# A change to a kernel

A Trainium2 kernel in raw Bass. Each change is traced through the code before it is run; then its result is given, and at the end why.

## The inputs

The reference program's inputs, by name, type and shape:

~~~text
x: float32 [12500, 128]
src: int32 [212500]
dst: int32 [212500]
edge_type_9: int32 [212500]
L0_gnn_W_msg: float32 [128, 128]
L0_gnn_b_msg: float32 [128]
L0_gnn_edge_embed: float32 [9, 128]
L0_gnn_W_ih: float32 [384, 128]
L0_gnn_W_hh: float32 [384, 128]
L0_gnn_b_ih: float32 [384]
L0_gnn_b_hh: float32 [384]
L1_gnn_eps: float32 []
L1_gnn_W1: float32 [128, 128]
L1_gnn_b1: float32 [128]
L1_gnn_gamma: float32 [128]
L1_gnn_beta: float32 [128]
L1_gnn_W2: float32 [128, 128]
L1_gnn_b2: float32 [128]
~~~

## The kernel

This version passes the check below. Parts that the changes do not touch are left out, as marked.

~~~python
from contextlib import ExitStack
import concourse.bass as bass
from concourse import mybir
N, F, E, TYPES = 12500, 128, 212500, 9
P = 128
BLOCKS = -(-N // P)
NPAD = BLOCKS * P
COLS = 1664
EPAD = COLS * P
TILES = EPAD // P
TPP = TILES // P
STEPS = E // P + BLOCKS
CH = 16
PAIRS = -(-STEPS // (2 * CH))
CHUNKS = 2 * PAIRS
STEPS_P = CHUNKS * CH
G = 4
GPC = CH // G
GROUPS = STEPS_P // G
TGROUPS = TILES // G
# ... lines 21 to 30 left out
SB = -(-STEPS_P // P)
SW = SB * P
RW = 136
PIECES, HALVES = 3, 2
TROWS = HALVES * PIECES * TYPES
# ... lines 36 to 51 left out
TURNS = BLOCKS // NG
# ... lines 53 to 67 left out
FIRST_C = [sum(SCHUNKS[:z]) for z in range(NPASS)]
TILES_BY = [sum(PASSES[:z + 1]) for z in range(NPASS)]
OV = FIRST_C[-1]
# ... lines 71 to 75 left out
ALLC = OV + FCH
SUMS = ALLC * CH
SS = -(-SUMS // P)
ROWS_D = SUMS * P
def pick_phases():
    turns = TURNS // 2
    plan, at = [(0, 1, None, 0, 0), (1, turns, None, 0, 0), (turns, turns + 1, None, 0, 0)], turns + 1
    for z in range(NPASS - 1):
        a = -(-(-(-(TILES_BY[z] + BLOCKS) // CH)) // 2)
        assert at <= a
        plan.append((at, a, None, 0, 0))
        s, n, rate = FIRST_C[z], SCHUNKS[z], SUM_RATE[z]
        plan.append((a, a + 1, s, rate, rate))
        full = n // rate
        plan.append((a + 1, a + full, s + rate, rate, rate))
        at = a + full
        if n % rate:
            plan.append((at, at + 1, s + full * rate, n % rate, rate))
# ... lines 94 to 105 stand in the diff
CF = {}
for _name, _width in (("ident", P), ("ones", P), ("before", P), ("iota", P), ("iota_p", 1), ("thr", NBK), ("node", NBK),
                      ("blk", NBK), ("step", SS), ("done", SS), ("lneps", 1), ("bneps", 1), ("pad", RW),
                      ("diag", DCOLS * NLO), ("own_hi", NHI), ("piece", 3)):
    CF[_name] = (sum(w for _, w in CF.values()), _width)
CF_W = sum(w for _, w in CF.values())
def build_gnn(nc, x, edges, dst_next, weights, bias_cols, embed, b_msg, b2, eps1, consts, out):
    f32, i32, bf16 = mybir.dt.float32, mybir.dt.int32, mybir.dt.bfloat16
    ALU, ACT, AX = mybir.AluOpType, mybir.ActivationFunctionType, mybir.AxisListType
    ds = bass.ds
    ctx = ExitStack()
    with ctx:
        ctx.enter_context(nc.allow_non_contiguous_dma(reason="small step tables"))
        ctx.enter_context(nc.allow_low_precision(reason="sums of indices into int32: exact below 2**24"))
        def sb(name, shape, dt=f32):
            return ctx.enter_context(nc.sbuf_tensor("sb_" + name, shape, dt))
        held = {}
        def S(name):
            if name not in held:
                held[name] = ctx.enter_context(nc.semaphore(name))
            return held[name]
        def wait(engine, name, value):
            if not isinstance(value, int) or value > 0:
                engine.wait_ge(S(name), value)
        def plain(engine):
            engine.sem_inc(S("passed"), 1)
# ... lines 132 to 138 stand in the diff
        x1_d = nc.dram_tensor("x_after_layer0", (NPAD, F), f32).ap()
        H = sb("H", [P, NPAD])
        Y = sb("Y", [P, NPAD + (G - 1) * P])
        ring = sb("ring", [P, 2 * CH, RW])
        oh = sb("oh", [P, 2, CH, P])
        stepE = sb("stepE", [P, 3 * SW])
        srcI, locE, typE = stepE[:, 0:TILES].bitcast(i32), stepE[:, SW:2 * SW], stepE[:, 2 * SW:3 * SW]
        iota_b = sb("iota_b", [P, 16], bf16)
        skeyE = sb("skeyE", [P, TILES], bf16)
# ... lines 148 to 155 stand in the diff
        rest_b = sb("rest_b", [P, P], bf16)
        zeros_b = sb("zeros_b", [P, 512], bf16)
        blk1h = sb("blk1h", [P, G, NBK * G], bf16)
# ... lines 159 to 161 left out
        emb_b = sb("emb_b", [TROWS, P], bf16)
        toh = sb("toh", [P, 2, (2 * CH + 1) * PIECES * TYPES], bf16)
        counts = sb("counts", [TROWS, 2, 512], bf16)
# ... lines 165 to 173 left out
        ps = ctx.enter_context(nc.psum_tensor("ps", [P, 8, 512], f32))
# ... lines 175 to 177 left out
        ident, ones_f, iota_f, iota_p = const("ident"), const("ones"), const("iota"), const("iota_p")
# ... lines 179 to 189 left out
        ringf = ring[:, :, :].rearrange("p a b -> p (a b)")
# ... lines 191 to 208 left out
        pick = [ohf[:, 2048 + k * 512:2048 + (k + 1) * 512] for k in range(4)]
# ... lines 210 to 212 left out
        def small(n, dt=f32):
            v = smalls[:, at[0]:at[0] + n]
            at[0] += n
            return v if dt is f32 else v.bitcast(dt)
        part_d = small(NBK)
        start_d = small(NBK)
        lo_i = small(NBK, i32)
        tile_end = small(TPP)
        first_d = small(NBK)
        bstep_d = small(SB)
# ... lines 223 to 232 stand in the diff
        sd = small(LNG)
        rstd = [small(LNG) for _ in range(2)]
        nbias = [small(LNG) for _ in range(2)]
        mvn = small(BLOCKS * 2)
        sdn, rstdn, nbn = small(BLOCKS), small(BLOCKS), small(BLOCKS)
        fin_mv = small(2)
        lastf = small(BLOCKS)
        possl = small(G, i32)
        paysl = small(G, i32)
# ... lines 242 to 244 left out
        def bank(k):
            return ps[:, k, :]
# ... lines 247 to 314 left out
        def _(sp):
# ... lines 316 to 332 left out
            sp.dma_start(bmsgb, b_msg.rearrange("(a f) -> a f", a=1).to_broadcast([TROWS, F])).then_inc(S("w_in"), 16)
            sp.dma_start(b2b[:, :], b2.rearrange("(a f) -> a f", a=1).to_broadcast([P, F])).then_inc(S("w_in"), 16)
            sp.dma_start(one_eps, eps1.to_broadcast([P, 1])).then_inc(S("w_in"), 16)
            sp.wait_ge(S("flag_set"), 1)
            unsorted = sp.value_load(flag[0:1, 0:1], min_val=0, max_val=1)
            with sp.If(unsorted == 0):
                sp.wait_ge(S("packed"), 1)
                sp.dma_start(packed_d.rearrange("(p a) b -> p (a b)", p=P), packed).then_inc(S("packed_out"), 16)
            sp.dma_start(table_d[NPAD:NPAD + 1, :], const("pad")[0:1, 0:F]).then_inc(S("tab_pad"), 16)
# ... lines 342 to 355 stand in the diff
                    sp.wait_ge(S("h_ready"), i + 1)
                    load_x(i + NBUF)
                if i == 1:
                    tables_out()
                if i == 2:
                    sp.wait_ge(S("packed_ready"), 1)
                    sp.dma_start(fldi[1][:, 0:TILES].rearrange("p (a e) -> p a e", e=P),
# ... lines 363 to 365 left out
                sp.dma_start(table_d[0:NPAD, :].rearrange("(b p) f -> p b f", p=P)[:, i * LNG:(i + 1) * LNG, :],
                             tabt[i % NBUF].rearrange("p (b f) -> p b f", f=F)).then_inc(S(f"tab_out{i % NBUF}"), 16)
# ... lines 368 to 370 left out
            def relay(j, r):
                m = j * RGROUPS + r
                sp.wait_ge(S(f"ring_dma{r}"), j * (G * 16) + G * 16)
                nc.sync.sem_inc(S("tiles_in"), 1)
                if not isinstance(m, int) or m >= LEAD:
# ... lines 376 to 382 stand in the diff
                relay(1, r)
            with sp.Fori(2, TGROUPS // RGROUPS) as j:
                for r in range(RGROUPS):
                    relay(j, r)
            def cell_in(i, k):
                sp.dma_start(cell_x[k].rearrange("p (b f) -> p b f", f=F), xv[:, ds(i * NG, NG), :]) \
# ... lines 389 to 402 left out
            x1_out(TURNS - 2)
            x1_out(TURNS - 1)
# ... lines 405 to 411 stand in the diff
            sp.wait_ge(S("src_tables"), 1)
            sp.dma_start(sumrow_d.rearrange("(s p) -> p s", p=P), boff_s).then_inc(S("row_out_s"), 16)
            sp.wait_ge(S("row_out_s"), 16)
            sp.dma_start(sumrow, sumrow_d.rearrange("(a s) -> a s", a=1)[:, 0:SUMS]).then_inc(S("steprow_in"), 16)
# ... lines 416 to 447 left out
            sp.wait_ge(S("picked"), GROUPS)
# ... lines 449 to 458 left out
            sp.wait_ge(S("sum_done"), OV * GPC)
# ... lines 460 to 462 left out
            def next_rows(j):
                for r in range(RSLOTS):
                    sp.wait_ge(S("sum_done"), ((j - 1) * RSLOTS + r + 3) * GPC + OV * GPC)
# ... lines 466 to 471 left out
            for r in range(FCH - FBODIES * RSLOTS):
                sp.wait_ge(S("sum_done"), ((FBODIES - 1) * RSLOTS + r + 3) * GPC + OV * GPC)
                rows_in(FBODIES * RSLOTS + r, r)
            for i in range(FIN):
                sp.wait_ge(S("out_ready"), -(-((i + 1) * FINW) // WIDE))
                sp.dma_start(ov[:, i * (BLOCKS // FIN):(i + 1) * (BLOCKS // FIN), :],
                             H[:, i * FINW:(i + 1) * FINW].rearrange("p (b f) -> p b f", f=F)).then_inc(S("out_done"), 16)
            sp.wait_ge(S("out_done"), FIN * 16)
        @block.gpsimd
        def _(pool):
# ... lines 482 to 497 left out
            pool.wait_ge(S("step_tables"), 1)
# ... lines 499 to 514 left out
            def cell_n(i, k):
                pool.wait_ge(S("zhn_ready"), i + 1)
                nc.gpsimd.tensor_tensor(hnbuf[k], hnbuf[k], nbuf[k], ALU.add).then_inc(S("hn_ready"), 1)
# ... lines 518 to 531 left out
            def key_onehots(c0, j, r):
                k = r % 2
                pool.wait_ge(S(f"rows_in{r}"), j * 16 + 16 + rows_used(r))
                pool.wait_ge(S("sum_done"), (c0 + r + 1 + OV) * GPC)
# ... lines 536 to 541 left out
        def _(act):
# ... lines 543 to 554 left out
            def keep_hT(i):
# ... lines 556 to 559 left out
                nc.scalar.copy(H[:, a + 512:a + LNW], bank(2 * k + 1)[:, 0:LNW - 512]).then_inc(S("hT_ready"), 1)
            def table_rows(i):
                act.wait_ge(S("m_ready"), i + 1)
                wait(act, f"tab_out{i % NBUF}", i // NBUF * 16)
                nc.scalar.copy(tabt[i % NBUF][:, 0:512], bank(4))
                nc.scalar.copy(tabt[i % NBUF][:, 512:LNW], bank(5)[:, 0:LNW - 512]).then_inc(S("tab_ready"), 1)
            deviation(0)
            for i in range(LN_TURNS + 2):
                if i < LN_TURNS:
                    norm0(i)
                if i + 1 < LN_TURNS:
                    deviation(i + 1)
# ... lines 572 to 578 stand in the diff
                if i >= 2:
                    table_rows(i - 2)
            act.wait_ge(S("hist_ps"), DPIECES)
            for f, (dst_t, total) in enumerate(((srcI, TILES), (locE, SW), (typE, SW))):
                for a in range(4):
                    w = min(512, total - a * 512)
                    act.wait_ge(S("fields_T"), f * 4 + a + 1)
                    nc.scalar.copy(dst_t[:, a * 512:a * 512 + w], bank((f % 2) * 4 + a)[:, 0:w]).then_inc(S("fields_moved"), 1)
# ... lines 587 to 593 left out
            def move_counts(n, k):
                act.wait_ge(S("counts_ps"), n + 1)
                wait(act, "agg_done", n - 1)
                nc.scalar.copy(counts[:, k, :], bank(5 + k)[0:TROWS, :]).then_inc(S("counts_moved"), 1)
            def clear_banks(n, g):
# ... lines 599 to 601 left out
                nc.scalar.copy(bank(1 + (g + 2) % G), zeros_b[:, :]).then_inc(S("agg_zero"), 1)
# ... lines 603 to 606 left out
            for g in range(G):
                nc.scalar.copy(bank(1 + g), zeros_b[:, :]).then_inc(S("agg_zero"), 1)
# ... lines 609 to 653 left out
            act.wait_ge(S("agg_added"), GROUPS)
            act.wait_ge(S("brz_set"), 1)
            def move_msg(i, k):
                act.wait_ge(S("msg_T"), i + 1)
                nc.scalar.copy(Y[:, ds(i * GW, GW)], bank(6 + k)[:, 0:GW]).then_inc(S("msg_moved"), 1)
# ... lines 659 to 685 left out
            def move_rows(j, r):
# ... lines 687 to 691 left out
                nc.scalar.copy(ring[:, r * G:(r + 1) * G, 0:F],
                               bank(r % GPC).rearrange("p (q f) -> p q f", f=F)).then_inc(S("row_moved"), 1)
                act.wait_ge(S("row_moved"), m + 1)
                clear_picks(r % GPC).then_inc(S("bank_clear"), 1)
            act.wait_ge(S("ring_tails"), 1)
            for g in range(GPC):
                clear_picks(g).then_inc(S("bank_clear"), 1)
# ... lines 699 to 703 left out
            def key_onehots(c0, j, r):
                k = r % 2
                act.wait_ge(S(f"rows_in{r}"), j * 16 + 16 + rows_used(r))
                act.wait_ge(S("sum_done"), (c0 + r + 1 + OV) * GPC)
# ... lines 708 to 710 left out
                act.wait_ge(S("key_dist"), c0 + r + 1)
                nc.scalar.activation(oh[:, k, OH_V + OH_P:CH, :], oh[:, k, OH_V + OH_P:CH, :], ACT.Relu,
                                     bias=ones_f[:, 0:1], scale=-1.0).then_inc(S("key_oh_a"), 1)
                for g in range(GPC):
                    act.wait_ge(S("bank_free"), (c0 + r + OV) * GPC + g + 1)
                    nc.scalar.copy(bank(r % 2 * GPC + g), zeros_b[:, :]).then_inc(S("bank_zero"), 1)
# ... lines 717 to 732 left out
        def _(dve):
            vs = nc.vector
            seq = [0]
            def link(ins):
                seq[0] += 1
                ins.then_inc(S("dve_seq"), 1)
                dve.wait_ge(S("dve_seq"), seq[0])
# ... lines 740 to 753 left out
            def norm_scale(i):
# ... lines 755 to 759 left out
                vs.scalar_tensor_tensor(out=nbias[k], in0=mvv[:, :, 0], scalar=-1.0, in1=rstd[k],
                                        op0=ALU.mult, op1=ALU.mult).then_inc(S("rstd_ready"), 1)
# ... lines 762 to 774 left out
            link(vs.tensor_copy(before_b[:, :], const("before")))
# ... lines 776 to 779 left out
            vs.tensor_reduce(vcol, viol, axis=AX.X, op=ALU.add).then_inc(S("viol_summed"), 1)
# ... lines 781 to 784 left out
            vs.tensor_reduce(part_d, tile_lt, axis=AX.X, op=ALU.add).then_inc(S("tiles_counted"), 1)
# ... lines 786 to 794 left out
            vs.tensor_tensor(packed, packed, raw_typ, ALU.bitwise_or).then_inc(S("packed"), 1)
# ... lines 796 to 801 left out
            with dve.If(unsorted != 0):
                vs.tensor_scalar(raw_dst, raw_dst, 7, None, ALU.logical_shift_right).then_inc(S("dst_blocks"), 1)
# ... lines 804 to 814 left out
                vs.tensor_scalar(lo_i, lo_i, 7, None, ALU.logical_shift_right).then_inc(S("starts_d"), 1)
                dve.wait_ge(S("starts_d"), 2)
                vs.tensor_tensor(first_d, lo_i, const("blk"), ALU.add).then_inc(S("starts_d"), 1)
                dve.wait_ge(S("starts_d"), 3)
                with dve.Fori(0, COLS // G) as n:
# ... lines 820 to 822 left out
                    vs.tensor_tensor(sort_mul, sort_ps, sort_1h, ALU.mult).then_inc(S("sort_mul"), 1)
# ... lines 824 to 828 left out
            def step_blocks(first, bstep, tmp):
                link(vs.tensor_tensor(tmp, const("step")[:, 0:SB].unsqueeze(2).to_broadcast([P, SB, BLOCKS - 1]),
                                      first[:, 1:BLOCKS].unsqueeze(1).to_broadcast([P, SB, BLOCKS - 1]), ALU.is_ge))
                link(vs.tensor_reduce(bstep, tmp, axis=AX.X, op=ALU.add))
            vs.memset(bank(6)[:, 0:NPASS * DW], 0.0)
            step_blocks(first_d, bstep_d, blktmp)
            vs.memset(tables_f[:, :], 0.0)
# ... lines 836 to 844 stand in the diff
            link(vs.tensor_tensor(tile_cmp, part_d[:, 1:BLOCKS].unsqueeze(1).to_broadcast([P, G, BLOCKS - 1]),
                                  tile_thr.unsqueeze(2).to_broadcast([P, G, BLOCKS - 1]), ALU.is_lt))
            link(vs.tensor_reduce(tiles_at, tile_cmp, axis=AX.X, op=ALU.add))
            link(vs.tensor_tensor(end_f, tile_thr, tiles_at, ALU.add))
            link(vs.tensor_scalar(end_i, end_f, float(G - 1), None, ALU.add))
# ... lines 850 to 858 stand in the diff
            link(vs.tensor_copy(emb_p, embb))
            vs.tensor_scalar(emb_b[:, :], emb_p, piece[:, 0:1], None, ALU.mult)
            link(vs.tensor_tensor(embb, embb, emb_p, ALU.subtract))
            link(vs.tensor_copy(emb_p, embb))
            link(vs.scalar_tensor_tensor(out=emb_b[:, :], in0=emb_p, scalar=piece[:, 1:2], in1=emb_b[:, :],
                                         op0=ALU.mult, op1=ALU.add))
            link(vs.tensor_tensor(embb, embb, emb_p, ALU.subtract))
            vs.scalar_tensor_tensor(out=emb_b[:, :], in0=embb, scalar=piece[:, 2:3], in1=emb_b[:, :],
                                    op0=ALU.mult, op1=ALU.add).then_inc(S("emb_set"), 1)
            vs.memset(toh[:, :, :].rearrange("p a c -> p (a c)"), 0.0)
            vs.tensor_scalar(one_eps, one_eps, 1.0, None, ALU.add)
            link(vs.tensor_tensor(brz, bcol[:, 0:2], bcol[:, 3:5], ALU.add))
            vs.tensor_copy(lastf[:, 2:3], brz[:, 0:1]).then_inc(S("brz_set"), 1)
            def digit_fields():
                dve.wait_ge(S("packed_in"), 16)
                link(vs.tensor_scalar(packed, fldi[1][:, 0:TILES], 28, None, ALU.logical_shift_right))
# ... lines 875 to 884 stand in the diff
                    digit_onehots(i - DIG_AT)
            for i in range(LN_TURNS - DIG_AT, DPIECES):
                digit_onehots(i)
            dve.wait_ge(S("hist_ps"), DPIECES)
            link(vs.tensor_tensor(digits[0:DROWS, 0:NPASS * DW].rearrange("p (z w) -> p z w", w=DW),
                                  bank(6)[0:DROWS, 0:NPASS * DW].rearrange("p (z w) -> p z w", w=DW),
                                  const("diag")[0:DROWS, :].unsqueeze(1).to_broadcast([DROWS, NPASS, DW]), ALU.mult))
# ... lines 892 to 896 left out
            vs.tensor_copy(SRC[:, 0:TILES], fldi[2][:, 0:TILES]).then_inc(S("field"), 1)
            dve.wait_ge(S("field"), 1)
            dve.wait_ge(S("step_tiles_in"), SB * 16)
# ... lines 900 to 902 left out
            vs.tensor_tensor(digits[0:DROWS, D_BLK:D_BLK + NPASS * DROWS].rearrange("p (z h l) -> p z h l", l=NLO, z=NPASS),
                             own.unsqueeze(2).to_broadcast([DROWS, NPASS, NHI, NLO]),
                             const("own_hi")[0:DROWS, :].unsqueeze(1).unsqueeze(3).to_broadcast([DROWS, NPASS, NHI, NLO]),
                             ALU.mult).then_inc(S("src_digits"), 1)
            link(vs.tensor_scalar(fldi[1], fldi[0], 4, 16383, ALU.logical_shift_right, ALU.bitwise_and))
            link(vs.tensor_tensor(v3(LOC), v3(fldi[1]), boff_f.unsqueeze(2).to_broadcast([P, SB, P]), ALU.subtract))
            nc.vector.sem_inc(S("field"), 1)
# ... lines 910 to 913 left out
            vs.tensor_copy(VAL, fldi[2]).then_inc(S("field"), 1)
# ... lines 915 to 933 left out
            def step_onehots(c, k):
# ... lines 935 to 938 left out
                vs.tensor_tensor(oh[:, k, :, :], locE[:, ds(c * CH, CH)].unsqueeze(2).to_broadcast([P, CH, P]),
                                 iota_ps.unsqueeze(1).to_broadcast([P, CH, P]), ALU.is_equal).then_inc(S("oh_ready"), 1)
# ... lines 941 to 948 left out
            regs = [dve.alloc_register(f"group_off{q}") for q in range(GPC)]
# ... lines 950 to 953 left out
            def layer0(j, k, ranks=True):
                c = j * 2 + k
                offs = group_offsets(c)
                for g in range(GPC):
                    n = c * GPC + g
                    if ranks:
# ... lines 960 to 965 left out
                        vs.tensor_reduce(posE[:, ds(n * G, G)], own_ranks, axis=AX.X, op=ALU.add)
                        block_sums(n + 1, (g + 1) % G)
                    if g == 2 and not (isinstance(c, int) and c == CHUNKS - 1):
                        step_onehots(c + 1, 1 - k)
                    if isinstance(n, int) and n == 0:
                        dve.wait_ge(S("y_zero"), 1)
                    dve.wait_ge(S("agg_done"), n + 1)
# ... lines 973 to 979 stand in the diff
            vs.tensor_copy(iota_ps, iota_f)
            vs.memset(ring[:, :, F:RW], 0.0).then_inc(S("ring_tails"), 1)
# ... lines 982 to 985 left out
            for z in range(NPASS):
                m = vs.tensor_scalar(lastrow[:, z * BLOCKS:(z + 1) * BLOCKS], firsts3[64:65, z, 1:NBK],
                                     float(FIRST_C[z] * CH - 2), 0.0, ALU.add, ALU.max)
# ... lines 989 to 998 left out
            def sum_blocks():
                tmp = digits.bitcast(bf16)[:, 0:SS * (BLOCKS - 1)].rearrange("p (s b) -> p s b", s=SS)
                vs.tensor_scalar(step_at, const("step"), float(P), None, ALU.mult)
# ... lines 1002 to 1007 left out
                vs.tensor_scalar(boff_s, bstep_s, float(P), None, ALU.mult).then_inc(S("src_tables"), 1)
# ... lines 1009 to 1025 left out
            def cell_turn(i, k, j=None):
                first, last = (i, i) if isinstance(i, int) else (4, TURNS - 1)
                o = 1 - k
                gate, blend, add = last < TURNS, first >= 1 and last - 1 < TURNS, first >= 2 and last - 2 < TURNS
# ... lines 1030 to 1033 left out
                if gate:
                    dve.wait_ge(S("gates_rz"), i + 1)
                    wait(dve, "cand", i - 1)
                    vs.scalar_tensor_tensor(out=tbuf[k], in0=bank(2 * k + 1)[:, GW:2 * GW], scalar=bcol[:, 5:6],
                                            in1=rbuf[k], op0=ALU.add, op1=ALU.mult).then_inc(S("cell_t"), 1)
                if blend:
                    dve.wait_ge(S("cand"), i)
                    wait(dve, "hn_ps", i - 2)
                    vs.tensor_tensor(hnbuf[o], H[:, ds((i - 1) * GW, GW)], nbuf[o], ALU.subtract).then_inc(S("cell_h"), 1)
                if gate:
                    dve.wait_ge(S("cell_t"), i + 1)
                    vs.tensor_tensor(tbuf[k], tbuf[k], bank(2 * k + 1)[:, 0:GW], ALU.add).then_inc(S("cand_in"), 1)
                if blend:
                    dve.wait_ge(S("cell_h"), i)
                    vs.tensor_tensor(hnbuf[o], hnbuf[o], zbuf[o], ALU.mult).then_inc(S("zhn_ready"), 1)
# ... lines 1049 to 1075 left out
            vs.scalar_tensor_tensor(out=nbn, in0=mvn.rearrange("p (b t) -> p b t", t=2)[:, :, 0], scalar=-1.0, in1=rstdn,
                                    op0=ALU.mult, op1=ALU.mult).then_inc(S("rstdn_ready"), 1)
# ... lines 1078 to 1095 left out
            def own_rows(c, k):
                dve.wait_ge(S("h2_ps"), c + 1)
                vs.tensor_scalar(Y[:, ds(c * GW, GW)], bank(4 + k)[:, 0:GW], one_eps, None, ALU.mult).then_inc(S("h2_done"), 1)
# ... lines 1099 to 1112 left out
            def sum_add(s, g, offs):
# ... lines 1114 to 1117 left out
                vs.tensor_tensor(yb, yb, bank(GPC + g), ALU.add).then_inc(S("bank_free"), 1)
            def picks_and_sums(j, k, sums, first, own):
                offs = []
                for p in range(GPC):
                    layer1_pick(j, k, p)
                    for t in range(p * len(sums), (p + 1) * len(sums)):
                        i, g = t // GPC, t % GPC
                        s, h = sums[i]
                        if g == 0:
                            offs.append(group_offsets(s, sumrow, (regs, regs_o)[i % 2]))
                        sum_keys(s, h, g)
                        if i:
                            sum_add(sums[i - 1][0], g, offs[i - 1])
                if own:
# ... lines 1132 to 1138 stand in the diff
                dve.wait_ge(S(f"rows_in{r}"), j * 16 + 16 + rows_used(r))
                dve.wait_ge(S("sum_done"), (c0 + r + 1 + OV) * GPC)
                a, b = (piece * 2 + 1 if piece else 0), piece * 2 + 3
                vs.tensor_tensor(oh[:, k, a:b, :], rrows[r][:, a:b, KEY:KEY + 1].to_broadcast([P, b - a, P]),
                                 iota_f.unsqueeze(1).to_broadcast([P, b - a, P]), ALU.is_equal).then_inc(S("key_oh_v"), 1)
            b2_blocks = b2b[:, :].unsqueeze(1)
            def add_b2(i, r):
# ... lines 1146 to 1149 left out
                vs.tensor_tensor(v, v, b2_blocks.to_broadcast([P, w, F]), ALU.add).then_inc(S("b2_added"), 1)
            def layer1_sum(c0, j, r):
                offs = group_offsets(c0 + r + OV, sumrow)
                for g in range(GPC):
# ... lines 1154 to 1162 left out
                    vs.tensor_tensor(yb, yb, bank(r % 2 * GPC + g), ALU.add).then_inc(S("bank_free"), 1)
                if not (isinstance(j, int) and j == 0):
                    add_b2(j - 1, r)
            dve.wait_ge(S("picked"), GROUPS)
# ... lines 1167 to 1188 left out
            vs.scalar_tensor_tensor(out=shift_c, in0=negmu, scalar=scale_c, in1=bcol[:, 8:9],
                                    op0=ALU.mult, op1=ALU.add).then_inc(S("bn_ready"), 1)
            def final(i, k, w):
                dve.wait_ge(S("lin2_ps"), i + 1)
                o = H[:, ds(i * WIDE, w)]
                vs.tensor_tensor(o, o, bank(k)[:, 0:w], ALU.add).then_inc(S("out_ready"), 1)
# ... lines 1195 to 1197 left out
        def _(pe):
            mm = nc.tensor.matmul
            pe.wait_ge(S("viol_summed"), 1)
            mm(bank(7)[:, 0:1], ones_f, vcol, start=True, stop=True).then_inc(S("viol_ps"), 1)
            pe.wait_ge(S("tiles_counted"), 1)
            mm(bank(6)[:, 0:NBK], ones_f, part_d, start=True, stop=True).then_inc(S("tiles_ps"), 1)
            pe.wait_ge(S("flag_set"), 1)
            unsorted = pe.value_load(flag[0:1, 0:1], min_val=0, max_val=1)
            with pe.If(unsorted != 0):
                pe.wait_ge(S("hist_d"), NBK)
                mm(bank(6)[:, 0:NBK], ones_f, part_d, start=True, stop=True).then_inc(S("starts_ps"), 1)
# ... lines 1209 to 1229 left out
            def digit_counts(i):
                pe.wait_ge(S("hist_oh"), i + 1)
                z = sum(i * P >= t for t in TILES_BY)
                for a in range(DPIECE // DCOLS):
                    m = mm(bank(6)[0:DROWS, z * DW:(z + 1) * DW], hi_oh[i % 2][:, a * DROWS:(a + 1) * DROWS],
                           lo_oh[i % 2][:, a * DW:(a + 1) * DW], start=False, stop=True, skip_group_check=True)
                m.then_inc(S("hist_ps"), 1)
            for i in range(LN_TURNS + 1):
                if i < LN_TURNS:
                    hT(i)
# ... lines 1240 to 1246 stand in the diff
                    digit_counts(i - DIG_AT)
            for i in range(LN_TURNS + 1 - DIG_AT, DPIECES):
                digit_counts(i)
            pe.wait_ge(S("hist_read"), 1)
            for f, (src_f, need) in enumerate(((fld[3], 1), (fld[4], 2), (fld[5], 3))):
                pe.wait_ge(S("field"), need)
# ... lines 1253 to 1260 left out
                for a in range(4):
# ... lines 1262 to 1265 left out
                    for s in range(a * 4, min(a * 4 + 4, SB if f else TB)):
                        o = nc.tensor.transpose(bank((f % 2) * 4 + a)[:, s % 4 * P:(s % 4 + 1) * P],
                                                src_f[:, s * P:(s + 1) * P], ident)
                    o.then_inc(S("fields_T"), 1)
                if f == 0:
                    pe.wait_ge(S("tab_ready"), LN_TURNS)
                    pe.wait_ge(S("src_digits"), 1)
                    for z in range(NPASS):
                        m = mm(bank(7)[0:DROWS, 512 - NPASS + z:512 - NPASS + z + 1],
# ... lines 1275 to 1290 stand in the diff
                                          skip_runtime_bounds_check_because="consecutive steps' blocks differ by 0 or 1")
# ... lines 1292 to 1300 stand in the diff
            def count_types(g, k, n):
                pe.wait_ge(S("counts_zero"), n + 1)
# ... lines 1303 to 1309 stand in the diff
            def add_types(g, n):
                pe.wait_ge(S("counts_moved"), n + 1)
                for b in range(G):
                    m = mm(bank(1 + g)[:, b * P:(b + 1) * P], counts[:, g % 2, b * P:(b + 1) * P], emb_b[:, :],
                           start=False, stop=True, skip_group_check=True)
# ... lines 1315 to 1322 stand in the diff
                    count_types(g, k, n)
                    if ranks:
                        if not isinstance(n, int) or n > 0:
                            pe.wait_ge(S("rank_read"), n)
                            rank_after((g + 3) % G).then_inc(S("rank_counted"), 1)
                        if fresh is not None and g == 0:
                            mm(rank_ps, ident, base_s[:, fresh, :], start=True, stop=True)
# ... lines 1330 to 1342 stand in the diff
                layer0(a, 1)
                with pe.Fori(a + 1, b) as j:
                    for k in range(2):
                        layer0(j, k)
            for c in range(TCHUNKS, CHUNKS):
                layer0(c // 2, c % 2, ranks=False)
            pe.wait_ge(S("agg_added"), GROUPS)
            pe.wait_ge(S("agg_zero"), GROUPS + G - 2)
            pe.wait_ge(S("counts_zero"), GROUPS + 2)
# ... lines 1352 to 1356 left out
            def gates(i, k):
# ... lines 1358 to 1365 left out
                mm(bank(2 * k + 1)[:, GW:2 * GW], wT[:, 6, :], h, start=True, stop=True).then_inc(S("gates_ps"), 1)
# ... lines 1367 to 1384 left out
            def h2T(c, k):
                wait(pe, "h2_done", c - 1)
                for b in range(NG):
                    m = nc.tensor.transpose(bank(4 + k)[:, b * P:(b + 1) * P], H[:, ds(c * GW + b * P, P)], ident)
                m.then_inc(S("h2_ps"), 1)
            picked_ps = ps[:, 0:GPC, :].rearrange("p a b -> p (a b)")
            def picks_and_sums(j, k, sums, first, own):
# ... lines 1392 to 1411 stand in the diff
                if g == 0:
                    nc.tensor.load(sum_regs, sumrow[0:1, ds(s * CH, CH)])
                pe.wait_ge(S("key_oh_v"), s * GPC + g + 1)
                wait(pe, "bank_free", (s - 1) * GPC + g + 1)
                mm(bank(GPC + g)[:, P:], zeros_b[:, 0:P], zeros_b[:, P:], start=True, stop=True)
                for q in range(G):
                    o = bank(GPC + g)[:, 0:P] if q == 0 else ps[:, GPC + g, ds(rel(g, q, sum_regs), P)]
# ... lines 1419 to 1431 stand in the diff
                    if (g + 1) * G > OH_V:
                        pe.wait_ge(S("key_oh_p"), c0 + r + 1)
                    if (g + 1) * G > OH_V + OH_P:
                        pe.wait_ge(S("key_oh_a"), c0 + r + 1)
                    pe.wait_ge(S("bank_zero"), (c0 + r) * GPC + g + 1)
                    for q in range(G):
                        s = g * G + q
                        o = bank(r % 2 * GPC + g)[:, 0:P] if q == 0 else ps[:, r % 2 * GPC + g, ds(rel(g, q), P)]
                        m = mm(o, rrows[r][:, s, 0:F], oh[:, k, s, :], start=False, stop=True, skip_group_check=True)
                    m.then_inc(S("sum_done"), 1)
            pe.wait_ge(S("bank_clear"), TGROUPS + GPC)
# ... lines 1443 to 1445 left out
            def lin1(i, k, w):
                wait(pe, "lin1", i - WSLOTS + 1)
                mm(bank(4 + k)[:, 0:w], wT[:, 7, :], Y[:, ds(i * WIDE, w)], start=True, stop=True).then_inc(S("lin1_ps"), 1)
# ... lines 1449 to 1511 left out
~~~

## The check

Each version is built for the chip and then run in the instruction-level simulator with its race detector on. The run must end, and the outputs must be finite and agree with the reference within bounds. A version can fail by a data race, a semaphore race, a deadlock, NaN or inf, wrong values, a read of memory that it has not written, or a refusal by the build. The simulator fills memory that was never written with NaN and refuses most reads of bytes that still belong to an earlier tile. The race detector takes semaphore waits and drains, with what follows from them, as order. Queue order serves between TensorE's matmuls and transposes, except in the row-tile case below; on another engine it does not order a compute instruction's write after an earlier compute instruction's read, whatever the distance. It also counts as data races, when nothing orders them, two engines on one PSUM bank and 32-partition quadrant, reads included; two matmuls from different row tiles of one tiling mode into one bank and quadrant; and two Pool instructions in which different Q7 cores both read or both write the same 16 partitions, the cores being counted from each operand's start partition. A wait on an engine's compute instruction covers its earlier compute instructions. Most reads of SBUF or PSUM bytes last written under another tensor's name are refused, padding included.

## Change 1, to the kernel above

~~~diff
--- before.py
+++ after.py
@@ -94,12 +94,14 @@
             at += 1
     assert at <= PAIRS
     plan.append((at, PAIRS, None, 0, 0))
-    return [p for p in plan if p[1] > p[0]]
+    plan = [p for p in plan if p[1] > p[0]]
+    assert plan[-1][1] - plan[-1][0] == 1
+    return plan
 PICK_PHASES = pick_phases()
 D_OWN = NPASS * DW
 D_BLK = D_OWN + NPASS * NLO
 D_COL = D_BLK + NPASS * DROWS
-T_BLOCK, T_SLOT, T_NEED, T_PICK, T_END = 0, SB, 32, 32 + SB, 64
+T_BLOCK, T_TILE, T_END = 0, SB, 32
 TABR = T_END + G
 LN_EPS = 1e-5
 BN_EPS = 1e-5
@@ -132,7 +134,7 @@
         table_d = nc.dram_tensor("msg_table", (NPAD + 1, F), f32).ap()
         packed_d = nc.dram_tensor("packed_edges", (TILES, P), i32).ap()
         tables_d = nc.dram_tensor("step_tables", (TABR, P), i32).ap()
-        needs_d = nc.dram_tensor("step_tile_groups", (SB, P // G), i32).ap()
+        words_d = nc.dram_tensor("step_words", (2, SB, P), i32).ap()
         sumrow_d = nc.dram_tensor("sum_block_offsets", (SS * P,), i32).ap()
         loc_d = nc.dram_tensor("step_targets", (SW, P), bf16).ap()
         rows_d = nc.dram_tensor("rows_by_src", (ROWS_D, RW), f32).ap()
@@ -148,8 +150,8 @@
         sblkE = sb("sblkE", [P, TILES + G], bf16)
         posE = sb("posE", [P, TILES], i32)
         rowtab = sb("rowtab", [97, max(STEPS_P, SUMS)], i32)
-        steprow, slotrow, sumrow = rowtab[0:1, 0:STEPS_P], rowtab[32:33, 0:STEPS_P], rowtab[96:97, 0:SUMS]
-        needrow, endrow = rowtab[64:65, 0:GROUPS], rowtab[64:65, GROUPS:GROUPS + TGROUPS]
+        steprow, wordrow, sumrow = rowtab[0:1, 0:STEPS_P], rowtab[32:33, 0:STEPS_P], rowtab[96:97, 0:SUMS]
+        endrow = rowtab[64:65, GROUPS:GROUPS + TGROUPS]
         cf = sb("cf", [P, CF_W])
         ones_b = sb("ones_b", [P, P], bf16)
         before_b = sb("before_b", [P, P], bf16)
@@ -223,10 +225,11 @@
         boff_f = small(SB)
         step_at, bstep_s, part_s, boff_s = small(SS), small(SS), small(SS), small(SS, i32)
         tile_f, tile_i = small(SB), small(SB, i32)
-        slot_i, pslot_i, need_i, end_i = small(SB, i32), small(SB, i32), small(SB, i32), small(G, i32)
+        end_i = small(G, i32)
         tables_f = sb("tables_f", [P, TABR])
         early_i = blk1hf.bitcast(i32)
-        tables_i, needs_i = early_i[0:TABR, 0:P], early_i[:, P:P + P // G]
+        tables_i = early_i[0:TABR, 0:P]
+        msg_words, pick_words, step_rel, step_tile = (early_i[0:SB, a * P:(a + 1) * P] for a in range(1, 5))
         end_f, tile_thr, tiles_at = small(G), small(G), small(G)
         stats = small(LNG * 6)
         mv = small(LNG * 2)
@@ -342,14 +345,17 @@
             def tables_out():
                 sp.wait_ge(S("tables_kept"), 1)
                 sp.dma_start(tables_d, tables_i[:, :]).then_inc(S("row_out_d"), 16)
-                sp.dma_start(needs_d, needs_i[32:32 + SB, :]).then_inc(S("row_out_d"), 16)
             def table_row(a, n):
                 return tables_d.rearrange("(o a) b -> o (a b)", o=1)[:, a * P:a * P + n]
+            def word_row(a):
+                return words_d[a:a + 1].rearrange("o s p -> o (s p)")[:, 0:STEPS_P]
             def tables_in():
+                sp.wait_ge(S("words_made"), 1)
+                sp.dma_start(words_d.rearrange("w s p -> s w p"),
+                             early_i[0:SB, P:3 * P].rearrange("s (w p) -> s w p", w=2)).then_inc(S("row_out_d"), 16)
                 sp.wait_ge(S("row_out_d"), 32)
                 sp.dma_start(steprow, table_row(T_BLOCK, STEPS_P)).then_inc(S("steprow_in"), 16)
-                sp.dma_start(slotrow, table_row(T_SLOT, STEPS_P)).then_inc(S("steprow_in"), 16)
-                sp.dma_start(needrow, needs_d.rearrange("(o a) b -> o (a b)", o=1)[:, 0:GROUPS]).then_inc(S("steprow_in"), 16)
+                sp.dma_start(wordrow, word_row(0)).then_inc(S("steprow_in"), 16)
                 sp.dma_start(endrow, table_row(T_END, TGROUPS)).then_inc(S("steprow_in"), 16)
             for i in range(LN_TURNS):
                 if i + NBUF < LN_TURNS:
@@ -376,7 +382,7 @@
                     last = sp.value_load(endrow[:, ds(m - LEAD, 1)], min_val=1, max_val=GROUPS)
                     sp.wait_ge(S("agg_done"), last)
                     nc.sync.sem_inc(S("slot_free"), 1)
-            sp.wait_ge(S("steprow_in"), 64)
+            sp.wait_ge(S("steprow_in"), 48)
             for r in range(RGROUPS):
                 relay(0, r)
             for r in range(RGROUPS):
@@ -405,7 +411,7 @@
             sp.wait_ge(S("x1_out"), TURNS * 16)
             nc.sync.sem_inc(S("x1_stored"), 1)
             sp.wait_ge(S("agg_done"), GROUPS)
-            sp.dma_start(slotrow, table_row(T_PICK, STEPS_P)).then_inc(S("steprow_in"), 16)
+            sp.dma_start(wordrow, word_row(1)).then_inc(S("steprow_in"), 16)
             def loc_in(c, k):
                 sp.dma_start(locb[k], loc_d.rearrange("(a s) e -> a (s e)", s=CH)[ds(c, 1), :].to_broadcast([P, CH * P])) \
                     .then_inc(S(f"locb_in{k}"), 16)
@@ -572,7 +578,7 @@
                 if i == 1:
                     act.wait_ge(S("tiles_counted"), 1)
                     act.wait_ge(S("tables_T"), 1)
-                    nc.scalar.copy(needs_i[32:32 + SB, :], bank(7)[32:32 + SB, G - 1:P:G])
+                    nc.scalar.copy(step_tile, bank(7)[0:SB, P:2 * P])
                     nc.scalar.copy(tables_i[:, :], bank(7)[0:TABR, 0:P]).then_inc(S("tables_kept"), 1)
                 if 0 <= i - 1 < LN_TURNS:
                     keep_hT(i - 1)
@@ -836,9 +842,6 @@
             vs.tensor_scalar(boff_f, bstep_d, float(P), None, ALU.mult)
             link(vs.tensor_tensor(tile_f, const("step")[:, 0:SB], bstep_d, ALU.subtract))
             link(vs.tensor_scalar(tile_i, tile_f, float(TILES - 1), None, ALU.min))
-            vs.tensor_scalar(slot_i, tile_i, 2 * CH - 1, None, ALU.bitwise_and)
-            vs.tensor_scalar(pslot_i, tile_i, CH - 1, None, ALU.bitwise_and)
-            vs.tensor_scalar(need_i, tile_i, 2, None, ALU.logical_shift_right)
             vs.tensor_tensor(part_d, first_d, const("blk"), ALU.subtract)
             link(vs.tensor_scalar(tile_thr, const("step")[:, 0:G], float(G), float(G), ALU.mult, ALU.add))
             tile_cmp = blktmp[:, 0:G, :]
@@ -850,9 +853,7 @@
             link(vs.tensor_scalar(end_i, end_i, 2, None, ALU.logical_shift_right))
             vs.tensor_copy(tables_f[:, T_BLOCK:T_BLOCK + SB], boff_f)
             vs.tensor_scalar(tables_f[:, T_END:T_END + G], end_i, float(GROUPS), None, ALU.min)
-            vs.tensor_scalar(tables_f[:, T_SLOT:T_SLOT + SB], slot_i, float(RW), None, ALU.mult)
-            vs.tensor_scalar(tables_f[:, T_PICK:T_PICK + SB], pslot_i, float(P), None, ALU.mult)
-            vs.tensor_scalar(tables_f[:, T_NEED:T_NEED + SB], need_i, 1.0, None, ALU.add).then_inc(S("step_tables"), 1)
+            vs.tensor_copy(tables_f[:, T_TILE:T_TILE + SB], tile_i).then_inc(S("step_tables"), 1)
             dve.wait_ge(S("w_in"), 176)
             piece = const("piece")[0:TROWS, :]
             link(vs.tensor_tensor(embb, embb, bmsgb, ALU.add))
@@ -875,10 +876,22 @@
                 link(vs.tensor_copy(hi_b, packed))
                 link(vs.tensor_scalar(packed, fldi[1][:, 0:TILES], 25, NLO - 1, ALU.logical_shift_right, ALU.bitwise_and))
                 link(vs.tensor_copy(lo_b, packed))
+            def step_words():
+                dve.wait_ge(S("tables_kept"), 1)
+                off = tables_i[T_BLOCK:T_BLOCK + SB, :]
+                first = off.rearrange("s (g q) -> s g q", q=G)[:, :, 0:1].to_broadcast([SB, P // G, G])
+                vs.tensor_tensor(step_rel.rearrange("s (g q) -> s g q", q=G), off.rearrange("s (g q) -> s g q", q=G), first,
+                                 ALU.subtract)
+                vs.tensor_scalar(msg_words, step_tile, 9, None, ALU.logical_shift_left)
+                link(vs.tensor_scalar(pick_words, step_tile, 14, None, ALU.logical_shift_left))
+                vs.tensor_tensor(msg_words, msg_words, step_rel, ALU.bitwise_or)
+                vs.tensor_tensor(pick_words, pick_words, off, ALU.bitwise_or).then_inc(S("words_made"), 1)
             for i in range(1, LN_TURNS):
                 norm_scale(i)
                 if i + 1 < LN_TURNS:
                     norm_stats(i + 1)
+                if i == 2:
+                    step_words()
                 if i == DIG_AT:
                     digit_fields()
                 if i >= DIG_AT:
@@ -973,7 +986,7 @@
                     wait(dve, "agg_added", n)
                     yb = Y[:, ds(offs[g], 512)]
                     vs.tensor_tensor(yb, yb, bank(1 + g), ALU.add).then_inc(S("agg_added"), 1)
-            dve.wait_ge(S("steprow_in"), 64)
+            dve.wait_ge(S("steprow_in"), 48)
             dve.wait_ge(S("fields_moved"), 12)
             for k in range(NBUF):
                 dve.wait_ge(S(f"tab_out{k}"), len(range(k, LN_TURNS, NBUF)) * 16)
@@ -1132,7 +1145,7 @@
                     own_rows(j * 2 + k, k)
                 for g in range(GPC if sums else 0):
                     sum_add(sums[-1][0], g, offs[-1])
-            dve.wait_ge(S("steprow_in"), 96)
+            dve.wait_ge(S("steprow_in"), 80)
             pick_loop(dve, picks_and_sums)
             def key_onehots(c0, j, r, piece):
                 k = r % 2
@@ -1240,7 +1253,8 @@
                 if i == 1:
                     pe.wait_ge(S("w_in"), 176)
                     pe.wait_ge(S("step_tables"), 1)
-                    nc.tensor.transpose(bank(7)[0:TABR, 0:P], tables_f[:, :], ident).then_inc(S("tables_T"), 1)
+                    nc.tensor.transpose(bank(7)[0:TABR, 0:P], tables_f[:, :], ident)
+                    nc.tensor.transpose(bank(7)[0:SB, P:2 * P], tables_f[:, T_TILE:T_TILE + SB], ident).then_inc(S("tables_T"), 1)
                 if i >= 1:
                     messages(i - 1)
                 if i >= DIG_AT:
@@ -1275,16 +1289,22 @@
                                digits[0:DROWS, D_BLK + z * DROWS:D_BLK + (z + 1) * DROWS], ones_f[0:DROWS, 0:1],
                                start=True, stop=True)
                     m.then_inc(S("src_col"), 1)
-            regs = [pe.alloc_register(f"step_off{q}") for q in range(CH)]
-            slots = [pe.alloc_register(f"step_slot{q}") for q in range(CH)]
+            words = [[pe.alloc_register(f"step_word{k}_{q}") for q in range(CH)] for k in range(2)]
             sum_regs = [pe.alloc_register(f"sum_off{q}") for q in range(CH)]
-            def step_offsets(c, row=steprow):
-                nc.tensor.load(regs, row[0:1, ds(c * CH, CH)])
-            def step_slots(c):
-                nc.tensor.load(slots, slotrow[:, ds(c * CH, CH)])
-            def wait_tiles(name, n):
-                pe.wait_ge(S(name), pe.value_load(needrow[:, ds(n, 1)], min_val=1, max_val=TGROUPS))
-            def rel(g, q, regs=regs):
+            need = pe.alloc_register("step_need")
+            def load_words(c, k):
+                nc.tensor.load(words[k], wordrow[:, ds(c * CH, CH)])
+            def word(k, s, top):
+                return pe.snap(words[k][s], min_val=0, max_val=top)
+            def within(value, top):
+                return nc.s_assert_within(pe.snap(value), 0, top, skip_runtime_bounds_check_because="a field of a step's word")
+            MSG_TOP, PICK_TOP = (TILES << 9) - 1, (TILES << 14) - 1
+            def wait_tiles(name, value):
+                pe.reg_alu(need, pe.snap(value + 1), 1, ALU.max)
+                pe.wait_ge(S(name), pe.snap(need, min_val=1, max_val=TGROUPS))
+            def msg_rel(k, s):
+                return within(word(k, s, MSG_TOP) & 511, (s % G) * P)
+            def rel(g, q, regs=sum_regs):
                 first = pe.snap(regs[g * G], min_val=0, max_val=(BLOCKS - 1) * P)
                 own = pe.snap(regs[g * G + q], min_val=0, max_val=(BLOCKS - 1) * P)
                 return nc.s_assert_within(pe.snap(own - first), 0, q * P,
@@ -1292,9 +1312,9 @@
             def sum_rows(g, k, n):
                 for q in range(G):
                     s = g * G + q
-                    o = bank(1 + g)[:, 0:P] if q == 0 else ps[:, 1 + g, ds(rel(g, q), P)]
-                    tile = pe.snap(slots[s], min_val=0, max_val=(2 * CH - 1) * RW)
-                    mm(o, oh[:, k, s, :], ringf[:, ds(tile, F)], start=False, stop=True, skip_group_check=True)
+                    o = bank(1 + g)[:, 0:P] if q == 0 else ps[:, 1 + g, ds(msg_rel(k, s), P)]
+                    slot = within((word(k, s, MSG_TOP) >> 9) & (2 * CH - 1), 2 * CH - 1)
+                    mm(o, oh[:, k, s, :], ringf[:, ds(slot * RW, F)], start=False, stop=True, skip_group_check=True)
             def type_cols(k, s, h):
                 a = (2 * s + 1 - h) * TW
                 return toh[:, k, a:a + HALVES * TW]
@@ -1303,7 +1323,7 @@
                 t = 5 + g % 2
                 for q in range(G):
                     s = g * G + q
-                    o = bank(t)[0:TROWS, 0:P] if q == 0 else ps[0:TROWS, t, ds(rel(g, q), P)]
+                    o = bank(t)[0:TROWS, 0:P] if q == 0 else ps[0:TROWS, t, ds(msg_rel(k, s), P)]
                     m = mm(o, type_cols(k, s, q * HALVES // G), ohb[:, k, s, 1:2 * P:2],
                            start=False, stop=True, skip_group_check=True)
                 m.then_inc(S("counts_ps"), 1)
@@ -1315,8 +1335,6 @@
                 m.then_inc(S("agg_done"), 1)
             def layer0(j, k, ranks=True, fresh=None):
                 c = j * 2 + k
-                step_offsets(c)
-                step_slots(c)
                 pe.wait_ge(S("oh_ready"), c + 1)
                 for g in range(GPC):
                     n = c * GPC + g
@@ -1330,13 +1348,16 @@
                         pe.wait_ge(S("blk_ready"), n + 1)
                         rank_before(g).then_inc(S("rank_ps"), 1)
                     pe.wait_ge(S("agg_zero"), n + 1)
-                    wait_tiles("tiles_in", n)
+                    wait_tiles("tiles_in", word(k, g * G + G - 1, MSG_TOP) >> 11)
                     sum_rows(g, k, n)
+                    if g == 1 and not (isinstance(c, int) and c == CHUNKS - 1):
+                        load_words(c + 1, 1 - k)
                     add_types(g, n)
             pe.wait_ge(S("fields_moved"), 12)
             pe.wait_ge(S("emb_set"), 1)
-            pe.wait_ge(S("steprow_in"), 64)
+            pe.wait_ge(S("steprow_in"), 48)
             pe.wait_ge(S("base_s"), 1)
+            load_words(0, 0)
             for z in range(NPASS):
                 a, b = (TILES_BY[z] - PASSES[z]) // (2 * CH), TILES_BY[z] // (2 * CH)
                 layer0(a, 0, fresh=z)
@@ -1392,20 +1413,20 @@
                 c = j * 2 + k
                 if own:
                     h2T(c, k)
-                step_offsets(c)
-                step_slots(c)
                 if first == 0:
                     pe.wait_ge(S("h2_done"), TURNS)
                 for g in range(GPC):
                     n = c * GPC + g
-                    wait_tiles("bank_clear", n)
+                    wait_tiles("bank_clear", word(k, g * G + G - 1, PICK_TOP) >> 16)
                     pe.wait_ge(S("pick_oh"), n + 1)
                     for q in range(G):
-                        off = pe.snap(regs[g * G + q], min_val=0, max_val=(BLOCKS - 1) * P)
-                        slot = pe.snap(slots[g * G + q], min_val=0, max_val=(CH - 1) * P)
-                        m = mm(picked_ps[:, ds(slot, P)], pick[g][:, q * P:(q + 1) * P], H[:, ds(off, P)],
+                        off = within(word(k, g * G + q, PICK_TOP) & ((1 << 14) - 1), (BLOCKS - 1) * P)
+                        slot = within((word(k, g * G + q, PICK_TOP) >> 14) & (CH - 1), CH - 1)
+                        m = mm(picked_ps[:, ds(slot * P, P)], pick[g][:, q * P:(q + 1) * P], H[:, ds(off, P)],
                                start=False, stop=True, skip_group_check=True)
                     m.then_inc(S("picked"), 1)
+                    if g == 1 and not (isinstance(c, int) and c == CHUNKS - 1):
+                        load_words(c + 1, 1 - k)
                     for t in range(g * len(sums), (g + 1) * len(sums)):
                         overlapped_sum(*sums[t // GPC], t % GPC)
             def overlapped_sum(s, h, g):
@@ -1419,13 +1440,14 @@
                     m = mm(o, srows[h][:, g * G + q, 0:F], skeys[g][:, q * P:(q + 1) * P],
                            start=q == 0, stop=True, skip_group_check=True)
                 m.then_inc(S("sum_done"), 1)
-            pe.wait_ge(S("steprow_in"), 96)
+            pe.wait_ge(S("steprow_in"), 80)
             pe.wait_ge(S("h2_act"), ACT_BLOCKS // 2)
             pe.wait_ge(S("h2_vec"), VGROUPS)
+            load_words(0, 0)
             pick_loop(pe, picks_and_sums, TURNS // 2)
             def layer1_sum(c0, j, r):
                 k = r % 2
-                step_offsets(c0 + r + OV, sumrow)
+                nc.tensor.load(sum_regs, sumrow[0:1, ds((c0 + r + OV) * CH, CH)])
                 for g in range(GPC):
                     if g * G < OH_V:
                         pe.wait_ge(S("key_oh_v"), (c0 + r + 1) * V_PIECES + OV * GPC)
~~~

### Trace

1. The hunks in order.
 - `pick_phases` asserts that the last phase spans one pair. `T_SLOT/T_NEED/T_PICK` become `T_TILE = SB`, and `T_END` drops from 64 to 32.
 - `needs_d` becomes `words_d` (2, 14, 128).
 - `slotrow` becomes `wordrow` (partition 32), and `needrow` goes.
 - `slot_i, pslot_i, need_i` go. `msg_words, pick_words, step_rel, step_tile` are views of `early_i` (the bytes of `blk1h`).
 - SP: one early DMA goes, `tables_in` stores the words after `words_made`, three row loads remain, and `steprow_in` totals become 48 and 80.
 - ACT copies `step_tile` from bank 7. DVE drops three ops and gains `step_words` at `i == 2`.
 - PE: a second transpose into bank 7, registers `words[2][16]`, fields taken by shift and mask, and a prefetch of the next chunk at `g == 1`.
 - `layer1_sum` loads `sum_regs`.

2. Sizes. BLOCKS = 98, TILES = 1664, STEPS = 1660 + 98 = 1758, PAIRS = 55, CHUNKS = 110, STEPS_P = 1760, GROUPS = 440, TGROUPS = 416, SB = 14. TABR = 32 + 4 = 36. Columns 0-13 hold block offsets, 14-27 tiles, 28-31 the zeros of `vs.memset(tables_f[:, :], 0.0)`, and 32-35 ends. All 36 are written before the transpose. `table_row(T_END, 416)` reads from row 32, with 512 words available.

3. Do the new views fit in `early_i`? `firsts3[64:65, z, 1:NBK]` feeds a BLOCKS-wide slice, so NBK = 99. `blk1h` is 4 x 396 bf16 = 3168 bytes = 792 int32. The views end at column 5 x 128 = 640, so they fit.

4. Does another tenant of those bytes collide? ACT waits `tiles_counted` and `tables_T` before writing `step_tile`. `tables_T` follows `step_tables`, hence all DVE work up to that point. DVE writes the other three views after `tables_kept`. Any other early alias of `blk1h` would stand in left-out lines. On the late side, the words DMA must finish before the block one-hots reuse the bytes. DVE waits `steprow_in` 48, and those loads are issued after `sp.wait_ge(S("row_out_d"), 32)`, which includes the words DMA. The first one-hot write itself is not printed.

5. PSUM bank 7. The transposes fill columns 0-127 (36 partitions) and 128-255 (14 partitions) back to back on PE. The Trainium skill's PSUM page says that a starting write clears bits over the bank, not data, so the first result survives. `tables_T` sits on the second and covers the first. ACT reads both, and the increment of `tables_kept` sits on the later copy. The printed later use of bank 7 is `src_col`, after `tab_ready` reaches LN_TURNS, when ACT is past both copies.

6. `step_words`. The subtract and two shifts have no dependence among themselves. The link on `pick_words` waits for that op, which covers the earlier two. Both ORs then read finished operands, and `words_made` on the last covers both. All operands start at partition 0, so no quadrants differ. Inputs were written by ACT and ordered by `tables_kept`. SP's tables DMA reads `tables_i` beside this, reads only.

7. Do the values fit? The first steps have `blk` added, strictly increasing, so the blocks of four consecutive steps differ by at most three: rel is at most 384, inside 9 bits. Tile is at most 1663, so the message word is below 851968. The pick word is (1663 << 14) | 12416 = 27259008, above 2^24. Would fp32 arithmetic round it? The Trainium skill's page on DVE scalar operands gives logical shifts and OR as exact on the 32-bit lane. The only arithmetic op is the small subtract, and 12416 is exact.

8. Field decoding. Message: low 9 bits rel, `>> 9 & 31` is the old `tile & 31`, and `>> 11` is tile >> 2. Ring column is at most 31 x 136 + 128 = 4344 of 4352. Pick: low 14 bits offset, `>> 14 & 15` the old slot, `>> 16` tile >> 2; 15 x 128 + 128 = 2048 fills `picked_ps`. The wait value comes from the group's last step, as `G - 1:P:G` did: at most 415 + 1 = 416. Same numbers as before.

9. Row layout. Transposed row s, column p is step 128s + p, and `word_row` flattens (s p) and keeps 1760. The store's "w s p -> s w p" matches columns 128-255 for w = 0 and 256-383 for w = 1.

10. Prefetch. `load_words(0, 0)` precedes chunk 0. Chunk 0 at g = 1 loads chunk 1 into set 1, which no one reads in that chunk; chunk 1 loads chunk 2 into set 0 after its last use. The phases of z meet at a = previous b, so parity holds. A looped chunk reaches c + 1 = 104 at most. The tail 104..109 is made of ints, and 109 skips the load. `k` is a Python int in every printed call.

11. Pick phases. A symbolic last phase would load row 110 x 16 = 1760, outside the table. The new assert demands a last phase of one pair. Its truth depends on `SCHUNKS` and `SUM_RATE`, which are left out, as is whether `pick_loop` passes an int for such a phase.

12. Overwriting `wordrow`. SP waits `agg_done` 440 before loading row 1. The last message load, in chunk 108, precedes those matmuls on PE, so it is covered. PE then waits `steprow_in` 80 = 3 x 16 + words + `sumrow`, all five loads. The fourth is issued only after `agg_done` 440, which PE and DVE reach after passing 48. `row_out_d` totals 16 + 16 = 32.

13. Could DVE's new wait close a cycle? At i = 2 it needs ACT's turn 1, which needs `norm_scale(1)` and stats for turn 2, both issued in DVE's turn 1, and PE's turn 1 transposes, which need `w_in` and `step_tables`, both before DVE's loop. Nothing there needs DVE past this point. `tables_in` waits for `words_made`, which only asks that DVE reach turn 2.

14. Registers. Formerly 16 + 16 + 16 on PE, now 32 + 16 + 1 = 49, with snapped temporaries. The limit is not stated. `rel` defaults to `sum_regs`, loaded in `layer1_sum` and in `overlapped_sum`, so its remaining uses match.

15. Weighing. No printed line shows a fault. The riskiest new access is the words DMA from bytes that `blk1h` takes over; `row_out_d` 32 before the `steprow_in` loads closes it. What remains is the assert over unseen constants and one extra register. The forecast is that the check will be passed.

Verdict before the run: it passes the check (chance of passing: 79 in 100).

### Result

The version passed the check. It also gave the right result on a Trainium2 chip.

## Why change 1 passed

A near version was refused by the build:

~~~text
loaded_wait: it waits on a semaphore against a value that is loaded from memory and that nothing bounds; a chip waits for ever on a negative one: load it with value_load(min_val=, max_val=), which asserts them, or wait against max(value, 0): ['PE_tmp_18326', 'PE_tmp_18460', 'PE_tmp_18595', 'PE_tmp_18729', 'PE_tmp_18864', 'PE_tmp_18998', 'PE_tmp_19133', 'PE_tmp_19267', 'PE_tmp_19415', 'PE_tmp_19551', 'PE_tmp_19696', 'PE_tmp_19832', 'PE_tmp
~~~

From that version to this one:

~~~diff
--- before.py
+++ after.py
@@ -1292,4 +1292,5 @@
             words = [[pe.alloc_register(f"step_word{k}_{q}") for q in range(CH)] for k in range(2)]
             sum_regs = [pe.alloc_register(f"sum_off{q}") for q in range(CH)]
+            need = pe.alloc_register("step_need")
             def load_words(c, k):
                 nc.tensor.load(words[k], wordrow[:, ds(c * CH, CH)])
@@ -1300,6 +1301,6 @@
             MSG_TOP, PICK_TOP = (TILES << 9) - 1, (TILES << 14) - 1
             def wait_tiles(name, value):
-                pe.wait_ge(S(name), nc.s_assert_within(pe.snap(value + 1), 1, TGROUPS,
-                                                       skip_runtime_bounds_check_because="a step's group of tiles"))
+                pe.reg_alu(need, pe.snap(value + 1), 1, ALU.max)
+                pe.wait_ge(S(name), pe.snap(need, min_val=1, max_val=TGROUPS))
             def msg_rel(k, s):
                 return within(word(k, s, MSG_TOP) & 511, (s % G) * P)
~~~

The wait value now comes out of a packed word instead of a load with bounds. The removed line was `pe.value_load(needrow[:, ds(n, 1)], min_val=1, max_val=TGROUPS)`; the new value is `word(...) >> 11` or `>> 16`, plus 1, taken from registers that `nc.tensor.load(words[k], ...)` fills from memory. The builder's rule, stated by the message, is that a wait value loaded from memory must be bounded, by `value_load(min_val=, max_val=)` or by `max(value, 0)`, since a chip waits for ever on a negative one.

The near version wrapped the value in `nc.s_assert_within(..., 1, TGROUPS, skip_runtime_bounds_check_because=...)`. That skips the runtime check, and the build refused it with `loaded_wait`, naming PE temporaries. The passing version executes `pe.reg_alu(need, pe.snap(value + 1), 1, ALU.max)`, so the register waited on is at least 1, and then snaps it. The offsets from the same words keep the skipped check, and the build accepted them.

The numbers stay right too: the last step's tile over 4, plus 1, lies in 1 to 416, so the maximum changes no valid value. The words reach `wordrow` after `words_made` and `row_out_d` 32.

The trace in hindsight. The forecast was right. Steps 7, 8 and 12 carry it: field widths, decoding and the reload of `wordrow` all recount. Step 8 checked the wait's range, 416 at most, but not that the build demands a bound on a loaded wait value; step 14 met `need` only as a register to count. The line that the near version shows to be decisive was therefore not weighed.

Step 1 is false in "DVE drops three ops": six go, the three that make `slot_i`, `pslot_i` and `need_i` and the three that write `tables_f` from them, and one `tensor_copy` of `tile_i` comes in. Step 5 names `src_col` as the printed later use of bank 7, but it is only the first: the field transposes with `f` = 1 write that bank after it on PE, so the order that the step found covers them too.

Steps 3, 4 and 11 rested on left-out lines: the value of `NBK`, which step 3 inferred from a printed slice, the first one-hot write to `blk1h`, and the phase constants. The pass settles the new assert and the register count for the build.

To carry over. When a semaphore wait's value changes from a bounded load to a field unpacked from a loaded register, check that an executed bound, such as a maximum with 1, stands between the load and the wait; an assertion whose runtime check is skipped did not satisfy the build here.
